# A change to a kernel

A Trainium2 kernel in raw Bass. Each change is traced through the code before it is run; then its result is given, and at the end why.

## The inputs

The reference program's inputs, by name, type and shape:

~~~text
x: float32 [1250, 512]
src: int32 [20000]
dst: int32 [20000]
edge_attr_4: float32 [20000, 4]
edge_attr_8: float32 [20000, 8]
L0_gnn_Wq: float32 [512, 512]
L0_gnn_Wk: float32 [512, 512]
L0_gnn_Wv: float32 [512, 512]
L0_gnn_Wo: float32 [512, 512]
L0_gnn_ln1_g: float32 [512]
L0_gnn_ln1_b: float32 [512]
L0_gnn_ln2_g: float32 [512]
L0_gnn_ln2_b: float32 [512]
L0_gnn_W1: float32 [512, 256]
L0_gnn_b1: float32 [256]
L0_gnn_W2: float32 [256, 512]
L0_gnn_b2: float32 [512]
L0_ffn_gate_w: float32 [8, 512]
L0_ffn_gate_b: float32 [8]
L0_ffn_w1: float32 [8, 512, 2048]
L0_ffn_b1: float32 [8, 2048]
L0_ffn_w2: float32 [8, 2048, 512]
L0_ffn_b2: float32 [8, 512]
L1_gnn_W_up0: float32 [128, 128]
L1_gnn_W_up1: float32 [128, 128]
L1_gnn_W_mlp1: float32 [8, 64]
L1_gnn_W_mlp2: float32 [64, 64]
L1_gnn_W_mlp3: float32 [64, 64]
L1_gnn_W_mlp4: float32 [64, 512]
L1_gnn_W_out0: float32 [256, 128]
L1_gnn_W_out1: float32 [256, 128]
L1_ffn_Wr_sp: float32 [512, 8]
L1_ffn_br_sp: float32 [8]
L1_ffn_Wr_fq: float32 [512, 8]
L1_ffn_br_fq: float32 [8]
L1_ffn_Ws1: float32 [512, 256]
L1_ffn_bs1: float32 [256]
L1_ffn_Ws2: float32 [256, 512]
L1_ffn_bs2: float32 [512]
L1_ffn_W1_sp: float32 [8, 512, 256]
L1_ffn_b1_sp: float32 [8, 256]
L1_ffn_W2_sp: float32 [8, 256, 512]
L1_ffn_b2_sp: float32 [8, 512]
L1_ffn_W1_fq: float32 [8, 512, 256]
L1_ffn_b1_fq: float32 [8, 256]
L1_ffn_W2_fq: float32 [8, 256, 512]
L1_ffn_b2_fq: float32 [8, 512]
~~~

## The kernel

This version passes the check below. Parts that the changes do not touch are left out, as marked.

~~~python
import math
from contextlib import ExitStack
import concourse.bass as bass
from concourse import mybir
F32 = mybir.dt.float32
F16 = mybir.dt.float16
F32R = mybir.dt.float32r
I32 = mybir.dt.int32
U32 = mybir.dt.uint32
ALU = mybir.AluOpType
ACT = mybir.ActivationFunctionType
X_AXIS = mybir.AxisListType.X
NODES, DIM, EDGES = 1250, 512, 20000
P = 125
TILES = NODES // P
# ... lines 16 to 18 left out
LANES, EPP = 128, 1
HALFB, BLOCKS, REGIONS, REGION, CRING = 64, 2 * TILES, 4, 1024, 12
# ... lines 21 to 24 left out
BATCH = 16
GROUP = LANES * EPP
GROUPS = (EDGES + BLOCKS * GROUP) // GROUP
GROUPS += GROUPS % 2
ETILES = GROUPS * EPP
SLOTS = ETILES * LANES
assert GROUPS % 4 == 0 and CRING % 4 == 0
# ... lines 32 to 35 left out
CHUNKS = [(0, 512), (512, 512), (1024, NODES - 1024)]
EXPERTS = 8
CAP0 = int(1.2 * NODES / EXPERTS)
# ... lines 39 to 42 left out
TILE_PARTS = ((0, P // 8 * 8), (P // 8 * 8, P))
HID0 = 2048
MC0 = HID0 // 128
FF1 = 256
# ... lines 47 to 52 stand in the diff
    def __init__(self, engine, done):
        self.engine, self.done, self.n = engine, done, 0
    def __call__(self, instruction):
        instruction.then_inc(self.done, 1)
        self.n += 1
        self.engine.wait_ge(self.done, self.n)
def gnn_moe_gnn_moe(nc, I, out):
# ... lines 60 to 64 left out
    def tile_in(stack, side="left"):
        return lambda name, shape, dt=F32: stack.enter_context(nc.sbuf_tensor(fresh(name), shape, dt, side=side))
    def bank_in(stack):
        return lambda name, shape, dt=F32: stack.enter_context(nc.psum_tensor(fresh(name), shape, dt))
    finished = []
    def sems_in(stack):
        def allocate(*names):
            handles = [nc.alloc_semaphore(name=fresh(n)) for n in names]
            stack.callback(finished.extend, handles)
            return handles
        return allocate
# ... lines 76 to 81 left out
    def dram(name, shape, dt=F32):
        return nc.dram_tensor(name, shape, dt, kind="Internal").ap()
    rec_dram = dram("rec_dram", (SLOTS, REC))
    h3_dram = dram("h3_dram", (128, 512 * ECHUNKS))
    q_dram = dram("q_dram", (DK, HEADS, NODES))
    up_dram = dram("up_dram", (NODES, DIM))
    xin0 = dram("xin0", (EXPERTS * ROWS0 + 2 * NODES, DIM))
# ... lines 89 to 94 stand in the diff
        FT = sb("FT", [128, KC, NODES])
        ident = sb("ident", [128, 128])
        ones = sb("ones", [128, 128])
        before = sb("before", [128, 128])
        earlier = sb("earlier", [128, 128])
        zeros = sb("zeros", [128, DIM])
        count = sb("count", [128, 128])
        tiny = sb("tiny", [128, 1])
        blockI = sb("blockI", [128, GROUPS + 1], I32)
        low = sb("low", [128, GROUPS])
        def front(KT, V, turnI, spotI, endI):
            with ExitStack() as st:
# ... lines 107 to 115 left out
                done, moved, upper_moved, v_moved = sems_in(st)(
                    "product_done", "product_moved", "upper_moved", "values_moved")
                q_stored = sems_in(st)("queries_stored0", "queries_stored1")
                (zeroed,) = sems_in(st)("rows_zeroed")
# ... lines 120 to 128 left out
                base, grp = sb("base", [LANES, BLOCKS]), sb("grp", [LANES, BLOCKS])
# ... lines 130 to 140 left out
                numbers = sb("numbers", [LANES, GROUPS])
# ... lines 142 to 146 left out
                W = [sb(f"Wqkv{i}", [128, KC, DIM]) for i in range(3)]
# ... lines 148 to 156 left out
                with nc.Block() as block:
                    @block.sync
                    def _(sp):
                        sp.dma_start(dstI[:, 0:EMAIN], main_part(I["dst"])).then_inc(dst_in, 16)
                        sp.wait_ge(blanked, 1)
                        sp.dma_start(dstI[0:ETAIL, EMAIN:], I["dst"][EMAIN * LANES:].rearrange("(p c) -> p c", c=1)).then_inc(dst_in, 16)
                        sp.dma_start(srcI[:, 0:EMAIN], main_part(I["src"])).then_inc(src_in, 16)
                        sp.dma_start(srcI[0:ETAIL, EMAIN:], I["src"][EMAIN * LANES:].rearrange("(p c) -> p c", c=1)).then_inc(src_in, 16)
                        sp.wait_ge(fill_ready, 1)
                        whole = rec_dram.rearrange("(p c) w -> p c w", p=LANES)
# ... lines 167 to 169 left out
                        for tile, name in ((a4, "edge_attr_4"), (a8, "edge_attr_8")):
                            sp.dma_start(tile[:, 0:EMAIN, :], main_rows(I[name])).then_inc(attr_in, 16)
                            sp.dma_start(tile[0:ETAIL, EMAIN, :], I[name][EMAIN * LANES:, :]).then_inc(attr_in, 16)
                        x_rows = I["x"].rearrange("(t p) d -> p t d", p=P)
                        sp.dma_start(X[0:120], x_rows[0:120]).then_inc(x_in, 16)
                        sp.dma_start(X[120:P], x_rows[120:P]).then_inc(x_in, 16)
                        for i, name in enumerate(("L0_gnn_Wq", "L0_gnn_Wk", "L0_gnn_Wv")):
                            sp.dma_start(W[i][:], I[name].rearrange("(k p) n -> p k n", p=128)).then_inc(w_in[i], 16)
                        sp.wait_ge(consts, 1)
# ... lines 179 to 184 stand in the diff
                                sp.dma_start(q_dram[:, 2 * j + half, :], QT[DK * half:DK * (half + 1), j % 2, :]).then_inc(q_stored[j % 2], 16)
                        for b in range(2):
                            sp.wait_ge(q_stored[b], 16 * KC)
                        sp.wait_ge(zeroed, zeros_in)
                    @block.gpsimd
                    def _(pool):
# ... lines 191 to 200 left out
                        nc.gpsimd.iota(numbers[:], pattern=[[1, GROUPS]], base=0, channel_multiplier=0,
                                       allow_small_or_imprecise_dtypes=True)
                        nc.gpsimd.iota(count[:], pattern=[[1, 128]], base=0, channel_multiplier=0,
                                       allow_small_or_imprecise_dtypes=True)
                        nc.gpsimd.memset(zeros[:], 0.0).then_inc(consts, 1)
                        pool.wait_ge(consts, 1)
                        nc.gpsimd.affine_select(out=before[:], in_=before[:], compare_op=ALU.is_ge, fill=1.0,
                                                base=0, pattern=[[-1, 128]], channel_multiplier=1)
                        nc.gpsimd.affine_select(out=ident[:], in_=ident[:], compare_op=ALU.not_equal, fill=1.0,
                                                base=0, pattern=[[-1, 128]], channel_multiplier=1)
                        nc.gpsimd.affine_select(out=earlier[:], in_=earlier[:], compare_op=ALU.is_ge, fill=1.0,
                                                base=0, pattern=[[1, 128]], channel_multiplier=-1).then_inc(consts, 1)
# ... lines 213 to 220 left out
                        for c in range(ECOLS):
# ... lines 222 to 228 left out
                            pool.indirect_dma_start(
                                out=rec_dram, out_offset=bass.IndirectOffsetOnAxis(ap=pos[0:rows_of, c:c + 1], axis=0),
                                in_=recs[0:rows_of, c, :], in_offset=None).then_inc(scattered[batch % 2], 16)
# ... lines 232 to 326 left out
                    def _(pe):
# ... lines 328 to 347 left out
                        for n, (which, j, c0, cn) in enumerate(jobs):
# ... lines 349 to 361 left out
                            last.then_inc(done, 1)
                    @block.scalar
                    def _(act):
# ... lines 365 to 374 left out
                        for n, (which, j, c0, cn) in enumerate(jobs):
                            act.wait_ge(done, n + 1)
# ... lines 377 to 388 left out
        def layer_norm(src, dst, gain=None, shift=None, add_to=None, turned_to=None, chunks=None, pool_work=None):
            with ExitStack() as st:
                sb = tile_in(st)
                stats_done, root_done, steps, params, applied = sems_in(st)(
# ... lines 393 to 441 left out
        def turning(stack, src, dst, chunks, ready=None):
# ... lines 443 to 462 left out
        def query_tiles(stack):
# ... lines 464 to 468 left out
            def stage(sp, i):
# ... lines 470 to 472 left out
                for half in range(2):
                    sp.dma_start(QF[DK * half:DK * (half + 1)], q_dram[:, :, bass.ds(i * P, P)]).then_inc(q_loaded, 16)
# ... lines 475 to 486 left out
        def dense_params(stack, space):
            sems = sems_in(stack)("wo_in", "w1_in", "w2_in", "ln1_in", "ln2_in", "b2_in", "small_in")
            wo_in, w1_in, w2_in, ln1_in, ln2_in, b2_in, small_in = sems
            flat = space[:].rearrange("p t n -> p (t n)")
# ... lines 491 to 512 left out
        def count_edges(masks, stage, split, turnI, spotI, endI):
# ... lines 514 to 516 left out
            SET = 4
            AHEAD, SETS = CRING // SET, GROUPS // SET
            EARLY_ROUNDS = 4
            with ExitStack() as st:
                sb, pb = tile_in(st), bank_in(st)
                RECS = sb("recs_in", [128, ETILES, REC])
                PARTS_OF_RECS = ((0, SET * AHEAD * EARLY_ROUNDS), (SET * AHEAD * EARLY_ROUNDS, ETILES))
                loaded = sems_in(st)("recs_loaded0", "recs_loaded1")
                numbered, cleared, steps, hot, counted, logged, evicted, tick = sems_in(st)(
# ... lines 526 to 546 left out
                with nc.Block() as block:
# ... lines 548 to 555 left out
                    def _(pool):
                        nc.gpsimd.memset(least[:], 2.0 ** -60)
                        nc.gpsimd.iota(keys_by_tile[:], pattern=[[1, 2 * HALFB], [0, SET]], base=0, channel_multiplier=0,
                                       allow_small_or_imprecise_dtypes=True)
                        nc.gpsimd.iota(nodes16[:], pattern=[[1, WIDEN]], base=0, channel_multiplier=0,
                                       allow_small_or_imprecise_dtypes=True).then_inc(numbered, 1)
# ... lines 562 to 599 left out
                    def _(pe):
                        pe.wait_ge(cleared, 1)
                        pe.sem_inc(counted, CRING)
                        for g in range(SETS):
# ... lines 604 to 607 left out
                            for t in range(SET):
                                slot = (SET * g + t) % CRING
# ... lines 610 to 614 left out
                    def _(act):
                        act.wait_ge(numbered, 1)
                        act.sem_inc(evicted, REGIONS)
                        for b in range(BLOCKS):
                            i, half = b // 2, b % 2
                            rows = HALFB if half == 0 else P - HALFB
# ... lines 621 to 706 left out
                        def step(r, par, h, earlier, after):
                            i = 2 * r + par
                            n = HEADS * i + h
                            if after >= 2:
                                pe.wait_ge(masked, n + 2)
                                ahead = (HEADS * par + h + 2) // HEADS
                                scores(ahead % 2, (h + 2) % HEADS, r + 1 + ahead // 2)
                            if earlier >= 2:
                                if h % 2 == 0:
                                    pe.wait_ge(copied, 2 * n)
                                if h == 2:
                                    pe.wait_ge(normed, i + 1)
                                values(par if h >= 2 else 1 - par, (h // 2 - 1) % PAIRS, h % 2)
                                if h == 1:
                                    spread_inverse(1 - par, i)
                            if after >= 1:
                                pe.wait_ge(copied, 2 * (n + 1))
                                pe.wait_ge(probs_ready, n + 2)
                                turn((h + 1) % HEADS)
# ... lines 726 to 768 left out
                        def step(r, par, h, earlier, after):
                            i = 2 * r + par
                            n = HEADS * i + h
                            if after >= 2:
                                dve.wait_ge(turned, 2 * (n + 1))
                                ahead = (HEADS * par + h + 2) // HEADS
                                mask(n + 2, ahead % 2, (h + 2) % HEADS, r + 1 + ahead // 2)
                            if h == 1 and earlier >= 2:
                                normalise(i - 1, 1 - par)
                            if after >= 1:
                                if earlier >= 3:
                                    dve.wait_ge(valued, pairs_before(r, par, h))
                                copy(n + 1, h + 1)
                            if h == 3 and i + 1 < TILES:
                                deepen(i + 1)
                            if h == HEADS - 1:
                                dve.wait_ge(probs_ready, n + 1)
                                nc.vector.reciprocal(rz[:], z[:, par, :]).then_inc(inverse, 1)
                                nc.vector.tensor_scalar(has[:], mx[:, par, h:h + 1], 1e20, None, ALU.is_lt).then_inc(inverse, 1)
                                dve.wait_ge(inverse, 3 * i + 2)
                                nc.vector.tensor_scalar(rz_wide[:], rz[:].unsqueeze(2).to_broadcast([P, HEADS, DK]),
                                                        has[:], None, ALU.mult).then_inc(inverse, 1)
# ... lines 791 to 813 left out
                        def step(r, par, h, earlier, after):
                            n = 2 * HEADS * r + HEADS * par + h
                            if h == 1 and earlier >= 2:
                                lift(2 * r + par - 1, 1 - par)
                            if after >= 2:
                                ahead = (HEADS * par + h + 2) // HEADS
                                exp(n + 2, ahead % 2, (h + 2) % HEADS)
                            if after >= 1:
                                if earlier >= 3:
                                    act.wait_ge(valued, pairs_before(r, par, h))
                                copy(n + 1, h + 1)
# ... lines 825 to 1112 left out
        def edge_inputs(stack):
            sb = tile_in(stack)
            RECS = sb("RECS_mlp", [128, ETILES, REC])
# ... lines 1116 to 1218 left out
                (zeroed,) = sems_in(st)("zeroed")
# ... lines 1220 to 1223 left out
                base, node, nodeF = (sb("base", [P, TILES, 2]), sb("node", [P, TILES, 2], I32),
                                     sb("nodeF", [P, TILES, 2]))
# ... lines 1226 to 1578 left out
        def send_rows(stack, picks, turn_ps, up_ps):
            RING = 8
# ... lines 1581 to 1585 left out
            W = sb("Wup", [128, 2, MUL])
            got = sb("got", [128, RING, DIM])
            st6, mv = sb("st6", [P, TILES, 6]), sb("mv", [P, TILES, 2])
            root, rstd, shift = sb("root", [P, TILES]), sb("rstd", [P, TILES]), sb("shift", [P, TILES])
            N, NT = sb("Nup", [P, 2, DIM]), sb("NTup", [128, 2, 4, P])
# ... lines 1591 to 1603 left out
            def fetch(pool):
                for n, (t, source, slots, _) in enumerate(jobs):
                    if n >= RING:
                        pool.wait_ge(added, n - RING + 1)
                    pool.indirect_dma_start(
                        out=got[:, n % RING, :], out_offset=None, in_=source,
                        in_offset=bass.IndirectOffsetOnAxis(ap=slots(t), axis=0)).then_inc(arrived[n % RING], 16)
# ... lines 1611 to 1688 left out
        def messages(MSG, picks):
            BATCH = 8
# ... lines 1691 to 1693 left out
            OHY, SUMS, LAG = 4, 4, 2
            with ExitStack() as st:
                sb, pb = tile_in(st), bank_in(st)
                RECS = sb("RECS", [128, ETILES, REC])
# ... lines 1698 to 1710 left out
                rows = sb("rows", [128, BATCH, DIM])
# ... lines 1712 to 1717 left out
                CLEARED_BY_DVE, LATE = 4, 4
# ... lines 1719 to 1728 left out
                with nc.Block() as block:
# ... lines 1730 to 1764 left out
                    def _(pe):
# ... lines 1766 to 1794 left out
                        def work(g, par, tiles):
                            for t in range(tiles):
                                n = BATCH * g + t
                                if t % 2 == 0:
                                    pair = t // 2 + 1
# ... lines 1800 to 1827 left out
                    def _(dve):
# ... lines 1829 to 1834 left out
                        def mark(batch, par, tiles):
                            wide = [128, tiles, HALFB]
                            dst = local_dst[:, bass.ds(BATCH // EPP * batch, tiles // EPP), :].rearrange("p g t -> p (g t)")
# ... lines 1838 to 1843 left out
                        def between(t):
                            if t < 2:
                                first = CLEARED_BY_DVE + 2 * t
                                nc.vector.memset(MSG[:, first:first + 2, :], 0.0).then_inc(cleared, 1)
# ... lines 1848 to 1860 left out
                            elif t == LATE + 2:
                                dve.wait_ge(numbered, 1)
# ... lines 1863 to 1870 left out
                        def work(g, par, tiles):
                            for t in range(tiles):
                                n = BATCH * g + t
                                dve.wait_ge(summed, n + BATCH + 1 - SUMS)
                                dve.wait_ge(weighed, BATCH // 2 * g + t // 2 + 1)
                                dve.wait_ge(arrived[t], 16 * (g + 1))
# ... lines 1877 to 1891 left out
        def tail(MSG, N, top_of, slots, expertI, load_bank, load_biases):
# ... lines 1893 to 1895 left out
            with ExitStack() as st:
# ... lines 1897 to 1899 left out
                turned_m, moved_m, mixed, added, stats_done, root_done, steps, scaled = sems_in(st)(
# ... lines 1901 to 1906 left out
                (sent,) = sems_in(st)("rows_sent0")
                W = sb("Wout", [128, 4, MUL])
# ... lines 1909 to 1920 left out
                slotF, at_least = sb("slotF", [P, 2 * TILES]), sb("at_least", [P, 2, TT1, EXPERTS - 1])
# ... lines 1922 to 1928 left out
                with nc.Block() as block:
                    @block.sync
                    def _(sp):
# ... lines 1932 to 1934 left out
                        for b, bank in enumerate(BANKS):
                            own = slice(EXPERTS * b, EXPERTS * (b + 1))
                            sp.dma_start(Wg[:, :, own], I["L1_ffn_Wr_" + bank].rearrange("(k p) n -> p k n", p=128)).then_inc(wg_in, 16)
                            sp.dma_start(gbias[own, :], I["L1_ffn_br_" + bank].rearrange("(e n) -> e n", n=1)).then_inc(wg_in, 16)
# ... lines 1939 to 1945 left out
                    def _(pool):
# ... lines 1947 to 1951 left out
                        nc.gpsimd.iota(rev[:], pattern=[[-1, EXPERTS]], base=EXPERTS, channel_multiplier=0,
                                       allow_small_or_imprecise_dtypes=True).then_inc(reversed_ready, 1)
                        pool.wait_ge(bs2_in, 16)
                        for t in range(TILES):
                            pool.wait_ge(normed, t + 1)
                            nc.gpsimd.tensor_tensor(X[:, t, :], X[:, t, :], bs2[:], ALU.add).then_inc(shifted_x, 1)
                        pool.wait_ge(slots_ready, 1)
                        for t in range(TILES):
                            pool.indirect_dma_start(
                                out=xin1[BANKS[0]], out_offset=bass.IndirectOffsetOnAxis(ap=slots[:P, 2 * t:2 * t + 1], axis=0),
                                in_=N[:, t, :], in_offset=None).then_inc(sent, 16)
                        pool.wait_ge(sent, 16 * TILES)
                    @block.tensor
                    def _(pe):
# ... lines 1966 to 1973 left out
                        def mix(t):
# ... lines 1975 to 1977 left out
                            if t >= 2:
                                pe.wait_ge(added, 2 * (t - 1))
# ... lines 1980 to 1992 left out
                        def gate(i):
                            t0, t1 = parts[i]
# ... lines 1995 to 1998 left out
                            pe.wait_ge(moved_n, t1)
# ... lines 2000 to 2003 left out
                        def logits(i):
                            t0, t1 = parts[i]
# ... lines 2006 to 2021 left out
                        def lower(t):
                            if t == 0:
                                pe.wait_ge(ws2_in, 16)
                                pe.wait_ge(added, 2 * TILES)
# ... lines 2026 to 2050 left out
                        flat = oh[:].rearrange("p n e -> p (n e)")
                        nc.tensor.matmul(turn_ps[:P, 0:TOTALS], before[:P, :P], flat, start=True, stop=True)
                        nc.tensor.matmul(gate_ps[:P, 0:TOTALS], ones[:P, :P], flat, start=True, stop=True).then_inc(totals, 1)
# ... lines 2054 to 2058 left out
                    def _(act):
                        def move_sums(t):
                            if t >= 2:
                                act.wait_ge(mixed, t - 1)
                            for half in range(2):
                                act.wait_ge(turned_m, 2 * t + half + 1)
                                rows = HALFB if half == 0 else P - HALFB
# ... lines 2066 to 2080 left out
                        def gates_out(i):
                            t0, t1 = parts[i]
# ... lines 2083 to 2108 left out
                    def _(dve):
# ... lines 2110 to 2112 left out
                        def add(t):
                            dve.wait_ge(mixed, t + 1)
                            xs, xv = X[:, t, 0:MUL], X[:, t, MUL:DIM].rearrange("p (v m) -> p m v", m=3)
                            nc.vector.scalar_tensor_tensor(out=xs, in0=mix_ps[:P, t % 2, 0:MUL], scalar=scale, in1=xs,
                                                           op0=ALU.mult, op1=ALU.add).then_inc(added, 1)
                            nc.vector.scalar_tensor_tensor(out=xv, in0=mix_ps[:P, t % 2, MUL:DIM].rearrange("p (m v) -> p m v", m=3),
                                                           scalar=scale, in1=xv, op0=ALU.mult, op1=ALU.add).then_inc(added, 1)
                            dve.wait_ge(added, 2 * (t + 1))
                            step(nc.vector.bn_stats(st6[:, t, :], X[:, t, :]))
                            nc.vector.bn_aggr(mv[:, t, :], st6[:, t, :]).then_inc(stats_done, 1)
# ... lines 2123 to 2170 left out
                        nc.vector.tensor_copy(slots[:P], slotF[:]).then_inc(slots_ready, 1)
# ... lines 2172 to 2178 left out
                        nc.vector.tensor_copy(expertI[:], ef[:]).then_inc(experts_ready, 1)
                        dve.wait_ge(shifted_x, TILES)
                        for t in range(TILES):
                            dve.wait_ge(y_done, t + 1)
                            nc.vector.tensor_tensor(X[:, t, :], mix_ps[:P, t % 2, :], X[:, t, :], ALU.add).then_inc(y_added, 1)
        def bank_weights(stack, bank, up=None):
# ... lines 2185 to 2187 left out
            (loaded,) = sems_in(stack)("bank_loaded_" + bank)
# ... lines 2189 to 2195 left out
        def tile_biases(stack, expertI):
            RING = 5
# ... lines 2198 to 2201 left out
            b2B = [sb(f"b2B{u}", [128, DIM]) for u in range(RING)]
            def load_b1(sp, n):
                e = sp.value_load(expertI[0:1, n:n + 1], min_val=0, max_val=EXPERTS - 1)
                sp.dma_start(b1B[n % RING][:], I["L1_ffn_b1_" + BANKS[n // TT1]][bass.ds(e, 1), :].broadcast_to([128, FF1])
                             ).then_inc(b1_in[n % RING], 16)
            def load_b2(sp, n):
                e = sp.value_load(expertI[0:1, n:n + 1], min_val=0, max_val=EXPERTS - 1)
                sp.dma_start(b2B[n % RING][:], I["L1_ffn_b2_" + BANKS[n // TT1]][bass.ds(e, 1), :].broadcast_to([128, DIM])
                             ).then_inc(b2_in[n % RING], 16)
            def load_first(sp):
                for n in range(RING):
# ... lines 2213 to 2219 stand in the diff
            N = 2 * TT1
            with ExitStack() as st:
                sb, pb = tile_in(st), bank_in(st)
                UP = EXPERTS * KC * FF1
                spare = BLOCKS * DIM - UP
                second, load_second = bank_weights(st, BANKS[1], space[:, spare:].rearrange("p (e k n) -> p e k n", e=EXPERTS, k=KC))
                covered = -(-(TILES * DIM - spare) // (KC * FF1))
                order = [*range(covered, EXPERTS), *range(covered)]
                resident = (first, second)
# ... lines 2229 to 2237 stand in the diff
                flat = FT[:].rearrange("p k n -> p (k n)")
                ye = [flat[:, DIM * u:DIM * (u + 1)] for u in range(STORES)]
# ... lines 2240 to 2246 stand in the diff
                    def expert_of(engine, n):
                        return engine.value_load(expertI[0:1, n:n + 1], min_val=0, max_val=EXPERTS - 1)
                    @block.sync
                    def _(sp):
                        def rows_of(n):
                            if n == TT1:
                                sp.wait_ge(sent, 16 * TILES)
                            if n >= RING:
# ... lines 2255 to 2263 stand in the diff
                            if RING <= n - 3:
                                sp.wait_ge(y_moved, n - RING - 2)
                                load_b2(sp, n - 3)
                            turn = (n - 3) // 2
                            if n % 2 == 1 and 0 <= turn < EXPERTS:
                                e = order[turn]
# ... lines 2270 to 2308 stand in the diff
                            pe.wait_ge(rows_in[n % RING], 16 * (n // RING + 1))
                            if n >= 2:
                                pe.wait_ge(x_moved, n - 1)
                            for k in range(KC):
                                last = nc.tensor.transpose(turn_ps[:, n % 2, 128 * k:128 * (k + 1)],
                                                           xe[n % RING][:, 128 * k:128 * (k + 1)], ident[:])
                            last.then_inc(x_turned, 1)
                        def up(n):
                            W, _, loaded = resident[n // TT1]
                            if n % TT1 == 0:
# ... lines 2319 to 2323 left out
                            for k in range(KC):
                                last = nc.tensor.matmul(hid_ps[:, n % 2, 0:FF1], xT[:, n % 2, k, :],
                                                        W[:, bass.ds(e, 1), k, :].rearrange("p a n -> p (a n)"),
# ... lines 2327 to 2336 left out
                        def down(n):
                            W = resident[n // TT1][1]
                            e = expert_of(pe, n)
                            pe.wait_ge(hid_moved, n + 1)
                            if n >= 2:
                                pe.wait_ge(y_moved, n - 1)
# ... lines 2343 to 2358 left out
                    def _(act):
# ... lines 2360 to 2366 left out
                        for s in range(N + 1):
                            if s + 1 < N:
# ... lines 2369 to 2373 left out
                                nc.scalar.activation(hidT[:, (s - 1) % 2], back_ps[:, (s - 1) % 2, 0:FF1].rearrange(
                                    "p (m n) -> p m n", m=FC), ACT.Copy).then_inc(hid_moved, 1)
                            if s < N:
                                act.wait_ge(hid_biased, s + 1)
# ... lines 2378 to 2387 stand in the diff
                                if s >= 2:
                                    dve.wait_ge(hid_turned, s - 1)
                                nc.vector.tensor_tensor(hid[:, s % 2, :], hid_ps[:, s % 2, 0:FF1], b1B[s % RING][:], ALU.add
                                                        ).then_inc(hid_biased, 1)
                            if s >= 2:
# ... lines 2393 to 2410 stand in the diff
            sb1 = tile_in(attention)
            KT, V = sb1("KT", [128, HEADS, NODES], F32R), sb1("V", [P, TILES, DIM])
            turnI, spotI = sb1("turnI", [128, GROUPS + 1], I32), sb1("spotI", [128, GROUPS], I32)
            endI = sb1("endI", [128, BLOCKS], I32)
            front(KT, V, turnI, spotI, endI)
            early_masks = tile_in(first_params, side="right")("early_masks", [128, EARLY, NODES])
            late_masks = sb1("late_masks", [P, TILES - EARLY, NODES])
# ... lines 2418 to 2423 left out
        with ExitStack() as moe:
# ... lines 2425 to 2427 left out
            slot_in, slot_out = sb1("slot_in", [P, TILES, 2], I32), sb1("slot_out", [128, TILES, 2], I32)
            with ExitStack() as first:
                weights_of_first, load_first_weights, load_first_rows = first_weights(first)
                with ExitStack() as routing:
                    sb2 = tile_in(routing)
                    N, probs = sb2("N", [P, TILES, DIM]), sb2("probs", [P, TILES, EXPERTS])
                    edges, load_edges, clear_edges, begin_edges = edge_inputs(routing)
                    dense(N, probs, best, bestI, params, begin_edges, load_edges, clear_edges)
                    first_params.close()
                    hidden_stored = place_choices(N, best, bestI, weight, slot_in, slot_out, load_first_weights, load_first_rows, edges)
                experts0(weights_of_first, hidden_stored)
            recycle()
            MSG = sb1("MSG", [128, BLOCKS, DIM])
            messages(MSG, [(yout0, lambda t, c=c: slot_out[:, t, c:c + 1], lambda t, c=c: weight[:, t, c:c + 1]) for c in range(2)])
            with ExitStack() as ffn:
                sb2 = tile_in(ffn)
                first_bank, load_first_bank = bank_weights(ffn, BANKS[0])
                top_of, slots = sb2("top_of", [P, 2 * TILES]), sb2("slots", [128, 2 * TILES], I32)
                expertI = sb2("expertI", [P, 2 * TT1], I32)
                biases, load_first_biases = tile_biases(ffn, expertI)
                N = MSG[:P, 0:TILES, :]
# ... lines 2449 to 2455 stand in the diff
        'L1_gnn_W_up0', 'L1_gnn_W_up1', 'L1_gnn_W_mlp1', 'L1_gnn_W_mlp2', 'L1_gnn_W_mlp3', 'L1_gnn_W_mlp4',
        'L1_gnn_W_out0', 'L1_gnn_W_out1', 'L1_ffn_Wr_sp', 'L1_ffn_br_sp', 'L1_ffn_Wr_fq', 'L1_ffn_br_fq',
        'L1_ffn_Ws1', 'L1_ffn_bs1', 'L1_ffn_Ws2', 'L1_ffn_bs2', 'L1_ffn_W1_sp', 'L1_ffn_b1_sp', 'L1_ffn_W2_sp',
        'L1_ffn_b2_sp', 'L1_ffn_W1_fq', 'L1_ffn_b1_fq', 'L1_ffn_W2_fq', 'L1_ffn_b2_fq']
def kernel(**inputs):
# ... lines 2461 to 2470 left out
    out = nc.dram_tensor("out_0", (NODES, DIM), F32, kind="ExternalOutput").ap()
    gnn_moe_gnn_moe(nc, args, out)
    return _run(nc, [arrays], core_ids=[0]).results[0]["out_0"]
~~~

## The check

Each version is built for the chip and then run in the instruction-level simulator with its race detector on. The run must end, and the outputs must be finite and agree with the reference within bounds. A version can fail by a data race, a semaphore race, a deadlock, NaN or inf, wrong values, a read of memory that it has not written, or a refusal by the build. The simulator fills memory that was never written with NaN and refuses most reads of bytes that still belong to an earlier tile. The race detector takes semaphore waits and drains, with what follows from them, as order. Queue order serves between TensorE's matmuls and transposes, except in the row-tile case below; on another engine it does not order a compute instruction's write after an earlier compute instruction's read, whatever the distance. It also counts as data races, when nothing orders them, two engines on one PSUM bank and 32-partition quadrant, reads included; two matmuls from different row tiles of one tiling mode into one bank and quadrant; and two Pool instructions in which different Q7 cores both read or both write the same 16 partitions, the cores being counted from each operand's start partition. A wait on an engine's compute instruction covers its earlier compute instructions. Most reads of SBUF or PSUM bytes last written under another tensor's name are refused, padding included.

## Change 1, to the kernel above

~~~diff
--- before.py
+++ after.py
@@ -47,6 +47,8 @@
 TT1 = (NODES + EXPERTS * (LANES - 1)) // LANES
 ROWS1 = TT1 * LANES
 BANKS = ("sp", "fq")
+NEAR = 5
+LATE = TT1 - NEAR
 SILU_2MOM = 1.679177
 MUL = 128
 class Chain:
@@ -89,6 +91,7 @@
     yout0 = dram("yout0", (EXPERTS * ROWS0, DIM))
     xin1 = {b: dram("xin1_" + b, (ROWS1, DIM)) for b in BANKS}
     yout1 = {b: dram("yout1_" + b, (ROWS1, DIM)) for b in BANKS}
+    slot_info = dram("slot_info", (ROWS1, 2))
     with top:
         sb = tile_in(top)
         X = sb("X", [P, TILES, DIM])
@@ -179,6 +182,8 @@
                         zeros_in = fill_zeros(sp, xin0, zeroed)
                         for bank in BANKS:
                             zeros_in += fill_zeros(sp, xin1[bank], zeroed)
+                        sp.dma_start(slot_info.rearrange("(p c) w -> p (c w)", p=LANES), zeros[:, 0:2 * TT1]).then_inc(zeroed, 16)
+                        zeros_in += 16
                         for j in range(KC):
                             sp.wait_ge(moved, (j + 1) * len(CHUNKS))
                             for half in range(2):
@@ -2213,7 +2218,7 @@
                     load_b1(sp, n)
                     load_b2(sp, n)
             return (RING, (b1_in, b1B, load_b1), (b2_in, b2B, load_b2)), load_first
-        def experts1(expertI, first, space, N_rows, slots_of_second, biases, picks, result):
+        def experts1(expertI, first, space, N_rows, top_of, slots, slots_of_second, biases, picks, result):
             STORES = 3
             RING, (b1_in, b1B, load_b1), (b2_in, b2B, load_b2) = biases
             FC = FF1 // 128
@@ -2229,9 +2234,13 @@
                 (sent,) = sems_in(st)("rows_sent1")
                 rows_in = sems_in(st)(*[f"rows_in{u}" for u in range(RING)])
                 stored = sems_in(st)(*[f"rows_stored{u}" for u in range(STORES)])
-                arrived = sems_in(st)("first_rows0", "first_rows1")
-                last_in = sems_in(st)(*[f"last_rows{u}" for u in range(RING)])
+                GOT = 3
+                NEAR_PARTS = ((0, 3), (3, 7), (7, TILES))
+                arrived = sems_in(st)(*[f"first_rows{u}" for u in range(GOT)])
+                near_in = sems_in(st)(*[f"near_rows{i}" for i in range(len(NEAR_PARTS))])
                 added, result_stored = sems_in(st)("added", "result_stored")
+                numbered, steps, tagged, info_sent, info_in, ids_ready, weighed, landed = sems_in(st)(
+                    "nodes_numbered", "steps", "tagged", "info_sent", "info_in", "ids_ready", "weighed", "rows_landed")
                 x_turned, x_moved, hid_done, hid_biased, hid_ready, hid_turned, hid_moved, y_done, y_moved = sems_in(st)(
                     "x_turned", "x_moved", "hid_done", "hid_biased", "hid_ready", "hid_turned", "hid_moved", "y_done", "y_moved")
                 xe = [sb(f"xe{u}", [128, DIM]) for u in range(RING)]
@@ -2240,7 +2249,24 @@
                 xT = flat[:, STORES * DIM:(STORES + 2) * DIM].rearrange("p (b k n) -> p b k n", b=2, k=KC)
                 hid = flat[:, (STORES + 2) * DIM:(STORES + 3) * DIM].rearrange("p (b n) -> p b n", b=2)
                 hidT = flat[:, (STORES + 3) * DIM:(STORES + 4) * DIM].rearrange("p (b m n) -> p b m n", b=2, m=FC)
-                got = flat[:, (STORES + 4) * DIM:(STORES + 6) * DIM].rearrange("p (b n) -> p b n", b=2)
+                small = [0]
+                def words(width):
+                    small[0] += width
+                    assert small[0] <= DIM
+                    return space[:, small[0] - width:small[0]]
+                numbers, slotF, is_near, near_weight = (words(TILES)[:P] for _ in range(4))
+                near_slot, late_node = words(TILES).bitcast(I32), words(LATE).bitcast(I32)
+                info = words(2 * TILES)[:P].rearrange("p (t w) -> p t w", w=2)
+                late_info = words(2 * LATE).rearrange("p (i w) -> p i w", w=2)
+                got = space[:, DIM:(1 + GOT) * DIM].rearrange("p (b n) -> p b n", b=GOT)
+                dead = first[0][:].rearrange("p e k n -> p (e k n)"), first[1][:].rearrange("p e m n -> p (e m n)")
+                near_rows = [dead[0][:, DIM * t:DIM * (t + 1)] for t in range(TILES)]
+                left = UP // DIM - TILES
+                late_rows = [dead[0][:, DIM * (TILES + i):DIM * (TILES + i + 1)] if i < left else dead[1][:, DIM * (i - left):DIM * (i - left + 1)]
+                             for i in range(LATE)]
+                TAGS, FIRST_TAG, INFO, IDS, FIRST_ADD, NEAR_ADD = 5, 6, TT1 + 4, TT1 + 6, 2, 7
+                def row_of(n):
+                    return ye[n % STORES] if n < TT1 + NEAR else late_rows[n - TT1 - NEAR]
                 turn_ps, hid_ps = pb("turn_ps", [128, 2, 512]), pb("hid_ps", [128, 2, 512])
                 back_ps, y_ps = pb("back_ps", [128, 2, 512]), pb("y_ps", [128, 2, 512])
                 with nc.Block() as block:
@@ -2255,9 +2281,20 @@
                                 sp.wait_ge(x_turned, n - RING + 1)
                             rows = slice((n % TT1) * LANES, (n % TT1 + 1) * LANES)
                             sp.dma_start(xe[n % RING][:], xin1[BANKS[n // TT1]][rows, :]).then_inc(rows_in[n % RING], 16)
+                        def store_result(part):
+                            for t in range(*NEAR_PARTS[part]):
+                                sp.wait_ge(added, TILES + t + 1)
+                                for p0, p1 in TILE_PARTS:
+                                    sp.dma_start(result[P * t + p0:P * t + p1, :], X[p0:p1, t, :]).then_inc(result_stored, 16)
                         for n in range(N + 3):
+                            if n > N:
+                                store_result(n - N - 1)
                             if n < N:
                                 rows_of(n)
+                            if n == INFO:
+                                sp.wait_ge(info_sent, 16 * TILES)
+                                sp.dma_start(late_info, slot_info[NEAR * LANES:, :].rearrange("(i p) w -> p i w", p=LANES)
+                                             ).then_inc(info_in, 16)
                             if RING <= n - 1 < N:
                                 sp.wait_ge(hid_biased, n - RING)
                                 load_b1(sp, n - 1)
@@ -2270,39 +2307,53 @@
                                 if e == 0:
                                     sp.wait_ge(sent, 16 * TILES)
                                 load_second(sp, (e, e + 1))
-                        for t in range(TILES):
-                            sp.wait_ge(added, TILES + t + 1)
-                            for p0, p1 in TILE_PARTS:
-                                sp.dma_start(result[P * t + p0:P * t + p1, :], X[p0:p1, t, :]).then_inc(result_stored, 16)
+                        store_result(2)
                         sp.wait_ge(result_stored, 32 * TILES)
-                    def fetch(pool, bank, t, dst, done):
-                        source, slots, _ = picks[bank]
+                    def fetch(pool, source, slot, dst, done):
                         pool.indirect_dma_start(out=dst, out_offset=None, in_=source,
-                                                in_offset=bass.IndirectOffsetOnAxis(ap=slots(t), axis=0)).then_inc(done, 16)
+                                                in_offset=bass.IndirectOffsetOnAxis(ap=slot, axis=0)).then_inc(done, 16)
                     @block.gpsimd
                     def _(pool):
                         for t in range(TILES):
                             pool.indirect_dma_start(
                                 out=xin1[BANKS[1]], out_offset=bass.IndirectOffsetOnAxis(ap=slots_of_second(t)[:P], axis=0),
                                 in_=N_rows[:, t, :], in_offset=None).then_inc(sent, 16)
-                        for n in range(N):
+                        for n in range(TT1 + NEAR):
                             rows = slice((n % TT1) * LANES, (n % TT1 + 1) * LANES)
                             if n == TT1:
                                 for u in range(STORES):
                                     pool.wait_ge(stored[u], 16 * len(range(u, TT1, STORES)))
                             pool.wait_ge(y_moved, n + 1)
                             pool.dma_start(yout1[BANKS[n // TT1]][rows, :], ye[n % STORES]).then_inc(stored[n % STORES], 16)
-                            t = n - TT1
-                            if 0 <= t < TILES:
-                                if t >= 2:
-                                    pool.wait_ge(added, t - 1)
-                                fetch(pool, 0, t, got[:, t % 2, :], arrived[t % 2])
+                            if n == TAGS - 2:
+                                pool.wait_ge(sent, 16 * TILES)
+                                nc.gpsimd.iota(numbers, pattern=[[-P, TILES]], base=NODES, channel_multiplier=-1,
+                                               allow_small_or_imprecise_dtypes=True).then_inc(numbered, 1)
+                            if FIRST_TAG <= n < FIRST_TAG + TILES:
+                                t = n - FIRST_TAG
+                                pool.wait_ge(tagged, 1)
+                                pool.indirect_dma_start(
+                                    out=slot_info, out_offset=bass.IndirectOffsetOnAxis(ap=slots_of_second(t)[:P], axis=0),
+                                    in_=info[:, t, :], in_offset=None).then_inc(info_sent, 16)
+                            if n >= TT1:
+                                for t in range(2 * (n - TT1), 2 * (n - TT1) + 2):
+                                    if t >= GOT:
+                                        pool.wait_ge(added, t - GOT + 1)
+                                    fetch(pool, picks[0][0], picks[0][1](t), got[:, t % GOT, :], arrived[t % GOT])
                         for u in range(STORES):
-                            pool.wait_ge(stored[u], 16 * len(range(u, N, STORES)))
-                        for t in range(TILES):
-                            if t >= RING:
-                                pool.wait_ge(added, TILES + t - RING + 1)
-                            fetch(pool, 1, t, xe[t % RING][:], last_in[t % RING])
+                            pool.wait_ge(stored[u], 16 * len(range(u, TT1 + NEAR, STORES)))
+                        for part, (t0, t1) in enumerate(NEAR_PARTS):
+                            for t in range(t0, t1):
+                                fetch(pool, picks[1][0], near_slot[:, t:t + 1], near_rows[t], near_in[part])
+                        pool.wait_ge(ids_ready, 1)
+                        pool.wait_ge(result_stored, 32 * TILES)
+                        for i in range(LATE):
+                            pool.wait_ge(weighed, i + 1)
+                            pool.indirect_dma_start(
+                                out=result, out_offset=bass.IndirectOffsetOnAxis(ap=late_node[:, i:i + 1], axis=0),
+                                in_=late_rows[i], in_offset=None, bounds_check=NODES - 1, oob_is_err=False,
+                                compute_op=ALU.add).then_inc(landed, 16)
+                        pool.wait_ge(landed, 16 * LATE)
                     @block.tensor
                     def _(pe):
                         def turn(n):
@@ -2378,10 +2429,28 @@
                                 nc.scalar.activation(hid[:, s % 2, :], hid[:, s % 2, :], ACT.Gelu).then_inc(hid_ready, 1)
                     @block.vector
                     def _(dve):
-                        def add(bank, t, rows):
-                            nc.vector.scalar_tensor_tensor(out=X[:, t, :], in0=rows, scalar=picks[bank][2](t),
+                        step = Chain(dve, steps)
+                        def add(t, rows, share):
+                            nc.vector.scalar_tensor_tensor(out=X[:, t, :], in0=rows, scalar=share,
                                                            in1=X[:, t, :], op0=ALU.mult, op1=ALU.add).then_inc(added, 1)
+                        def tag():
+                            mine = slots[:P].rearrange("p (t b) -> p b t", b=2)[:, 1, :]
+                            share = top_of[:].rearrange("p (t b) -> p b t", b=2)[:, 1, :]
+                            dve.wait_ge(numbered, 1)
+                            step(nc.vector.memset(near_slot, 0))
+                            step(nc.vector.tensor_copy(slotF, mine))
+                            step(nc.vector.tensor_scalar(is_near, slotF, NEAR * LANES - 0.5, None, ALU.is_lt))
+                            step(nc.vector.tensor_tensor(near_weight, share, is_near, ALU.mult))
+                            step(nc.vector.tensor_tensor(near_slot[:P], slotF, is_near, ALU.mult))
+                            step(nc.vector.tensor_copy(info[:, :, 1], share))
+                            nc.vector.tensor_copy(info[:, :, 0], numbers).then_inc(tagged, 1)
                         for s in range(N + 2):
+                            if s == TAGS:
+                                tag()
+                            if s == IDS:
+                                dve.wait_ge(info_in, 16)
+                                nc.vector.tensor_scalar(late_node, late_info[:, :, 0], -1.0, float(NODES), ALU.mult, ALU.add
+                                                        ).then_inc(ids_ready, 1)
                             if s < N:
                                 dve.wait_ge(b1_in[s % RING], 16 * (s // RING + 1))
                                 dve.wait_ge(hid_done, s + 1)
@@ -2393,18 +2462,26 @@
                                 n = s - 2
                                 dve.wait_ge(b2_in[n % RING], 16 * (n // RING + 1))
                                 dve.wait_ge(y_done, n + 1)
-                                if n >= STORES:
+                                if STORES <= n < TT1 + NEAR:
                                     dve.wait_ge(stored[n % STORES], 16 * (n // STORES))
-                                nc.vector.tensor_tensor(ye[n % STORES], y_ps[:, n % 2, :], b2B[n % RING][:], ALU.add
-                                                        ).then_inc(y_moved, 1)
-                                t = n - TT1 - 2
-                                if 0 <= t < TILES:
-                                    dve.wait_ge(arrived[t % 2], 16 * (t // 2 + 1))
-                                    add(0, t, got[:P, t % 2, :])
-                        dve.wait_ge(added, TILES)
-                        for t in range(TILES):
-                            dve.wait_ge(last_in[t % RING], 16 * (t // RING + 1))
-                            add(1, t, xe[t % RING][:P, :])
+                                nc.vector.tensor_tensor(row_of(n), y_ps[:, n % 2, :], b2B[n % RING][:], ALU.add).then_inc(y_moved, 1)
+                                i = n - TT1 - NEAR
+                                if i >= 0:
+                                    dve.wait_ge(y_moved, n + 1)
+                                    nc.vector.tensor_scalar(row_of(n), row_of(n), late_info[:, i, 1:2], None, ALU.mult
+                                                            ).then_inc(weighed, 1)
+                                pair = n - TT1 - FIRST_ADD
+                                if 0 <= pair < TILES // 2:
+                                    for t in range(2 * pair, 2 * pair + 2):
+                                        dve.wait_ge(arrived[t % GOT], 16 * (t // GOT + 1))
+                                        add(t, got[:P, t % GOT, :], picks[0][2](t))
+                                part = n - TT1 - NEAR_ADD
+                                if 0 <= part < len(NEAR_PARTS):
+                                    t0, t1 = NEAR_PARTS[part]
+                                    dve.wait_ge(near_in[part], 16 * (t1 - t0))
+                                    dve.wait_ge(added, TILES + t0)
+                                    for t in range(t0, t1):
+                                        add(t, near_rows[t][:P, :], near_weight[:, t:t + 1])
         whole_x = I["x"].rearrange("(t p) d -> p t d", p=P)
         first_params = ExitStack()
         with ExitStack() as attention:
@@ -2449,7 +2526,7 @@
                 tail(MSG, N, top_of, slots, expertI, load_first_bank, load_first_biases)
                 picks = [(yout1[bank], lambda t, b=b: slots[:, 2 * t + b:2 * t + b + 1], lambda t, b=b: top_of[:, 2 * t + b:2 * t + b + 1])
                          for b, bank in enumerate(BANKS)]
-                experts1(expertI, first_bank, MSG[:].rearrange("p b n -> p (b n)"), N, picks[1][1], biases, picks, out)
+                experts1(expertI, first_bank, MSG[:].rearrange("p b n -> p (b n)"), N, top_of, slots, picks[1][1], biases, picks, out)
 _INS = ['x', 'src', 'dst', 'edge_attr_4', 'edge_attr_8', 'L0_gnn_Wq', 'L0_gnn_Wk', 'L0_gnn_Wv', 'L0_gnn_Wo',
         'L0_gnn_ln1_g', 'L0_gnn_ln1_b', 'L0_gnn_ln2_g', 'L0_gnn_ln2_b', 'L0_gnn_W1', 'L0_gnn_b1', 'L0_gnn_W2',
         'L0_gnn_b2', 'L0_ffn_gate_w', 'L0_ffn_gate_b', 'L0_ffn_w1', 'L0_ffn_b1', 'L0_ffn_w2', 'L0_ffn_b2',
~~~

### Trace

1. Hunks in order.
 - Constants: NEAR = 5 and LATE = TT1 - NEAR. With TT1 = (1250 + 8*127)//128 = 17, LATE = 12 and N = 34.
 - DRAM `slot_info` (2176, 2).
 - `front`: a zero fill of `slot_info`, counted on `zeroed`.
 - `experts1` gains the arguments `top_of` and `slots`.
 - New semaphores: `arrived` x3, `near_in` x3, `numbered`, `steps`, `tagged`, `info_sent`, `info_in`, `ids_ready`, `weighed`, `landed`. `last_in` goes.
 - Carving: small words and `got` in `space`; near and late rows in the first bank's dead weights.
 - SP: `store_result` in parts, plus the `late_info` load.
 - Pool: 22 stores instead of 34, an iota, ten info scatters, two fetches per trip, near fetches and accumulating scatters.
 - DVE: `tag()`, ids, weighing of late rows, and paired and near adds.
 - Call site: passes the new arguments.

2. Zero fill. `slot_info.rearrange("(p c) w -> p (c w)", p=LANES)` is [128, 34], and `zeros[:, 0:2 * TT1]` is [128, 34]. `zeros_in += 16` matches the added DMA, and `sp.wait_ge(zeroed, zeros_in)` waits for the full total inside `front`. The shapes and the count agree.

3. Carving of `space`. `spare` = 20*512 - 8192 = 2048. The small words total 4*10 + 10 + 12 + 20 + 24 = 106, under 512, and `got` spans 512 to 2048, so the second bank's matrix at 2048 is untouched. The same bytes held `N_rows`, which the first scatters read. The iota follows `pool.wait_ge(sent, 16 * TILES)`, DVE's writes follow `numbered`, and the fetches come later on Pool. The overwrite is ordered.

4. Dead weights. `near_rows` takes words 0 to 5120 of `dead[0]`. `left` = 16 - 10 = 6, so late rows 0 to 5 take 5120 to 8192, and rows 6 to 11 take 0 to 3072 of `dead[1]`. PE last reads the first bank at tile 16. Near fetches follow `y_moved` at 22, and late row 0 is written after `y_done` at 23. Both lie behind tile 16's matmuls.

5. Does `tag()` ever get its input? On Pool, the loop body begins with `pool.wait_ge(y_moved, n + 1)`, then the `yout1` store, and only then `if n == TAGS - 2:` with the iota that does `.then_inc(numbered, 1)`. With TAGS = 5 that is n = 3, so the iota sits behind `y_moved` >= 4.
 On DVE, the loop body begins with `if s == TAGS: tag()`, whose first line is `dve.wait_ge(numbered, 1)`. The move that increments `y_moved` comes later in the same body, for `n = s - 2`.
 - s = 2: moves tile 0, `y_moved` = 1. Pool passes n = 0.
 - s = 3: moves tile 1, `y_moved` = 2. Pool passes n = 1.
 - s = 4: moves tile 2, `y_moved` = 3. Pool passes n = 2.
 - s = 5: `tag()` waits for `numbered` >= 1 before tile 3 is moved.
 - Pool, n = 3: waits for `y_moved` >= 4 before the iota.
 Tile 3's move is the fourth increment, and it stands in DVE's s = 5 body after `tag()`. Each engine waits for an instruction that the other has placed behind its own wait.

6. Could another line release this cycle? `numbered` is a fresh semaphore of `experts1`, and the iota is its only printed increment. `y_moved` is incremented in print only by `nc.vector.tensor_tensor(row_of(n), ...).then_inc(y_moved, 1)`. An early credit on it would spoil PE's `if n >= 2: pe.wait_ge(y_moved, n - 1)`, which needs tile n - 2 really moved. Some lines of the PE and ACT blocks are left out, but the printed thresholds treat `y_moved` as a plain count of moved tiles. The waits sit on in-order instruction streams, so neither engine can skip ahead. Nothing printed breaks the cycle.

7. Consequences on the other engines. PE's down(5) needs `y_moved` >= 4, so PE stops too, there at the latest. ACT and SP run out of increments as well, for instance SP's `load_b1` through `hid_biased`. No engine reaches its end.

8. The later places, as if the cycle did not exist. At s = 23 DVE waits `info_in`. SP loads at n = 21 after `info_sent` reaches 160, and Pool's last scatter is at n = 15, needing `y_moved` 16. By s = 23 DVE has moved tile 20 (`y_moved` = 21), so that wait would clear. The offset there is ample, unlike the one in step 5.

9. Paired fetches. Pool n = 17 fetches t = 0, 1. At n = 18 it fetches t = 2, then waits `added` >= 1 for t = 3, which DVE supplies at tile 19 from t = 0. At n = 21, t = 9 waits `added` >= 7; DVE has 8 after tile 22. `arrived[t % GOT]` asks 16*(t//3 + 1), one fetch in flight per slot. These waits clear.

10. Near adds and ids. Near slots are below 640, rows stored by n = 17 to 21. Others become slot 0 with weight 0, and row 0 is stored. Parts 0 to 2 fall at tiles 24 to 26, after `added` = 10. SP's `store_result(0)` at n = 35 needs `added` = 13, reached at s = 26, ahead of the bias loads for tiles 32 and 33. Tags run from 1250 down to 1, so an unfilled row gives id 1250, beyond `bounds_check=NODES - 1`. No further fault was found here.

11. Weighing. The memory carving, counts and late phases hold on the printed lines. The first thing the machine meets is the cycle of step 5: DVE at s = 5 on `numbered`, Pool at n = 3 on `y_moved` >= 4. It does not depend on timing or data. The forecast is a deadlock.

Verdict before the run: it deadlocks (chance of passing: 3 in 100).

### Result

The version deadlocked.

~~~text
DeadlockException: Deadlock detected!
simulate(): machine quiescent with 13 timeline(s) still parked — deadlock:
  Core 0: DVE waits for PL, PL waits for DVE.
  The program has branches, so an instruction said to be still to come may never run.
  Core 0: DVE is stuck at I-19014 (Memset, kernel.py:2440): nodes_numbered_3 (Sem222) is 0 and must be >= 1. PL I-15967 (Iota, kernel.py:2330) would add 1, but comes 1 instruction after I-15965, where PL is stuck.
  Core 0: PL is stuck at I-15965 (DMACopy, kernel.py:2327): y_moved_2 (Sem176) is 3 and must be >= 4. DVE I-19034 (TensorTensor, kernel.py:2467) would add 1, but comes 10 instructions after I-19014, where DVE is stuck; 30 more instructions would add 
~~~

## Trying a fix

Step 5 found this: DVE's Memset in `tag()` needs `nodes_numbered_3` at 1, while Pool stands before the Iota with `y_moved_2` at 3 and needing 4. The cut message shows nothing else. The iota needs a trip whose `y_moved` threshold precedes `s == TAGS`: n = 2.

~~~diff
--- before.py
+++ after.py
@@ -2326,5 +2326,5 @@
                             pool.wait_ge(y_moved, n + 1)
                             pool.dma_start(yout1[BANKS[n // TT1]][rows, :], ye[n % STORES]).then_inc(stored[n % STORES], 16)
-                            if n == TAGS - 2:
+                            if n == TAGS - 3:
                                 pool.wait_ge(sent, 16 * TILES)
                                 nc.gpsimd.iota(numbers, pattern=[[-P, TILES]], base=NODES, channel_multiplier=-1,
~~~

Pool then reaches the iota after `y_moved` >= 3, which DVE supplies at s = 4, before `tag()`. The wait on `sent` still precedes the overwrite of `N_rows`, and no count or carving changes. The info scatters, `late_info` load, paired fetches and near adds clear when recounted. What the deadlock may have hidden is a detector's view of the new accumulating scatters or of the reused weight bytes; that leaves a modest risk. Chance of passing: 86 in 100.

The patched version passed the check.

The pass confirms that Pool can signal `numbered` before DVE needs it; the patched version was not run on a chip. The patch cures the cycle without extra order. It gives up one trip of slack: the wait on `sent` now precedes tile 3's store. The try says that the message "shows nothing else"; it also reports 13 parked timelines. n = 2 is the latest fitting trip, not the only one. The mend could also stand on DVE's side: with the iota left at n = 3, `tag()` placed after tile 3's move in the s = 5 body breaks the cycle too.

## Why change 1 failed

The deciding rule comes from the code: an increment must not stand behind a wait that itself needs it. Before the change the waits on Pool in DVE's loop asked only for older work: `stored` for the tile `STORES` back, and `arrived` for a fetch issued two tiles earlier. `tag()` had no such lag.

A chip would hang as well. The Trainium skill's page on debugging hangs names unsatisfiable semaphore waits as a cause.

The trace in hindsight. The forecast was right. Step 5 decided it, by running DVE for s = 2 to 5 against Pool for n = 0 to 3.

Step 6 leaned partly on left-out PE and ACT lines and said so. The result settles that doubt: no early credit reached `y_moved`. The message also counts 30 further increments after the fourth, which agrees with 34 moved tiles.

Steps 8 to 10 describe phases that the failing version never reached. The patched version ran through them and passed, which agrees with their finding of no further fault, though it does not test each threshold alone.

To carry over. When a step that waits on another engine is placed at a trip of a software-pipelined loop, count how many of its own increments the waiting engine has issued before that trip, and compare this with what the other engine must wait for before it signals.
